# A change to a kernel

A Trainium2 kernel in raw Bass. Each change is traced through the code before it is run; then its result is given, and at the end why.

## The inputs

The reference program's inputs, by name, type and shape:

~~~text
L0_attn_a_x: float32 [16, 1024, 256]
L0_attn_a_W_in: float32 [256, 1024]
L0_attn_a_conv_w: float32 [512, 1, 4]
L0_attn_a_W_x: float32 [512, 32]
L0_attn_a_W_dt: float32 [16, 512]
L0_attn_a_b_dt: float32 [512]
L0_attn_a_W_Bp: float32 [16, 512]
L0_attn_a_D_param: float32 [512]
L0_attn_a_W_out: float32 [512, 256]
L0_attn_b_W_attn: float32 [256, 768]
L0_attn_b_b_attn: float32 [768]
L0_attn_b_W_proj: float32 [256, 256]
L0_attn_b_b_proj: float32 [256]
L0_ffn_weight: float32 [256, 256]
L0_ffn_bias: float32 [256]
~~~

## The kernel

This version passes the check below. Parts that the changes do not touch are left out, as marked.

~~~python
from contextlib import ExitStack
import concourse.bass as bass
import numpy as np
from concourse import mybir
F32 = mybir.dt.float32
BF16 = mybir.dt.bfloat16
FP8 = mybir.dt.float8e4
I32 = mybir.dt.int32
ALU = mybir.AluOpType
ACT = mybir.ActivationFunctionType
AX = mybir.AxisListType
P = 128
BANK = 512
T, D = 1024, 256
NT = T // P
NHALF = T // BANK
TPH = NT // NHALF
KC = D // P
DI, DS, TAPS = 512, 16, 4
NC = DI // P
NH, HS = 16, 16
GH = 4
NG = NH // GH
SLOTS = 6
STACK = SLOTS * HS
ROWS = STACK + 2
BLK = 32
NB = D // BLK
# ... lines 29 to 34 left out
RSQRT_SEED = 1597463007
NEWTON = 3
LN_SMALL = 8 + 3 * NEWTON + 1
# ... lines 38 to 56 stand in the diff
M_BANK = (4, 5)
Y_BANK = (2, 3)
F_BANK = (6, 7)
STEPS = {
# ... lines 61 to 67 stand in the diff
    "heads_turned": NT, "normalised": 2 * NT, "y_turned": NT, "y_ready": NT,
}
for _r in range(4):
    STEPS |= {f"ln{_r}": LN, f"turned{_r}": NU, f"feature_major{_r}": NU,
              f"branch{_r}": NU, f"residual{_r}": NU, f"bias_added{_r}": 1}
# ... lines 73 to 78 left out
def at(name, seq, k):
    return seq * STEPS[name] + CREDIT + k
def plan(*entries):
    slots = {}
    for first, per, stage, indices in entries:
        for n, index in enumerate(indices):
            slots.setdefault(first + n // per, []).append((stage, index))
# ... lines 86 to 114 stand in the diff
    parts_dram = nc.dram_tensor("parts_dram", (n_seq, 4, 3, P, T), BF16, kind="Internal").ap()
    with ExitStack() as ctx:
        def sb(name, shape, dt=F32):
            return ctx.enter_context(nc.sbuf_tensor(name, shape, dt))
        sem = {n: ctx.enter_context(nc.semaphore(n)) for n in STEPS}
# ... lines 120 to 131 left out
        conv_sb = sb("conv_sb", [P, NC, TAPS])
# ... lines 133 to 143 left out
        x_in = sb("x_in", [P, NT, D])
        x_mid = sb("x_mid", [P, NT, D])
        x_att = sb("x_att", [P, NT, D])
        norm = sb("norm", [P, 2 * NT * D])
# ... lines 148 to 153 left out
        stats = sb("stats", [P, NT, 6])
        small = sb("small", [P, 8, NT])
        qs = sb("qs", [P, 3, NT * NB])
        xc_pad = sb("xc_pad", [P, 2, TAPS - 1 + T])
        state_sb = xc_pad[0:2 * DS, 0, TAPS - 1:]
# ... lines 159 to 166 stand in the diff
        stacks = [sb("q_stack", [ROWS, 2 * GH, T], BF16), sb("k_stack", [ROWS, 2 * GH, T], BF16)]
        q_stack, k_stack = stacks
        v_aug = sb("v_aug", [P, NT, NH, HS + 1])
        m_part = sb("m_part", [P, 2, GH, NT])
        m_all = sb("m_all", [P, GH * NT])
# ... lines 172 to 174 left out
        ps = ctx.enter_context(nc.psum_tensor("ps", [P, 8, BANK], F32))
# ... lines 176 to 194 left out
        with nc.Block() as block:
# ... lines 196 to 223 left out
            def _(dve):
# ... lines 225 to 252 left out
                last = n[0]
# ... lines 254 to 257 left out
            def _(pe):
                pe.wait_ge(consts_made, 2)
                pe.wait_ge(prep, LAST_PREP)
                for k in range(KC):
                    for o in range(KC):
                        last = nc.tensor.transpose(ps[:, 0, k * D + o * P:k * D + (o + 1) * P],
                                                   xn[:, KC + o, k * P:(k + 1) * P], ident[:])
# ... lines 265 to 276 stand in the diff
                    sp.wait_ge(sem["bias_added2"], at("bias_added2", s, 0))
                    sp.wait_ge(sem["ln2"], at("ln2", s, 0))
                    sp.dma_start(x_in[:], x_view[s]).then_inc(sem["x_loaded"], 16)
                def parts(s, some):
                    for n in some:
                        for m, (name, k) in enumerate((("qk_read", 4 * n + 4), ("qk_mid", n + 1),
                                                       ("qk_rest", 2 * n + 2))):
                            sp.wait_ge(sem[name], at(name, s, k))
                            sp.dma_start(parts_dram[s, n, m], part[:, m, n % 2, :]
                                         ).then_inc(sem[f"parts_out{n}"], 16)
                def stack(s, g, reused=True):
                    if reused:
                        sp.wait_ge(sem["scores"], at("scores", s, (g - 1) * NSET * GH))
# ... lines 290 to 301 stand in the diff
                        sp.dma_start(q_stack[STACK + m:STACK + m + 1, g % 2 * GH:(g % 2 + 1) * GH, :],
                                     m_rows[m * GH * NT:(m + 1) * GH * NT, :]).then_inc(sem["max_rows"], 16)
                def store(s):
# ... lines 305 to 313 stand in the diff
                    stack(s, 2)
                    rows(s, 2)
                    stack(s, 3)
                    rows(s, 3)
                    if front:
# ... lines 319 to 333 left out
            def _(pe):
# ... lines 335 to 365 left out
                def in_proj(s, u):
                    if u == 0:
                        pe.wait_ge(sem["feature_major0"], at("feature_major0", s, NU))
                    if u >= 2:
                        pe.wait_ge(sem["in_proj_read"], at("in_proj_read", s, u - 1))
                    c, half = divmod(u, 2)
                    project(u, w_in_sb[:, :, c * P:(c + 1) * P], half).then_inc(sem["in_proj"], 1)
                def state_in(s, _):
                    pe.wait_ge(sem["in_proj_read"], at("in_proj_read", s, 4 * NC))
                    pe.wait_ge(sem["u_ready"], at("u_ready", s, NC))
                    for c in range(NC):
                        for j in range(4):
                            last = nc.tensor.matmul(ps[32 * j:32 * j + 2 * DS, F_BANK[0], 0:T // 4],
                                                    w_x_sb[:, c, :], u_sb[:, c, j * T // 4:(j + 1) * T // 4],
                                                    start=c == 0, stop=c == NC - 1)
                    last.then_inc(sem["state_proj"], 1)
                def state_out(s, v):
                    c, half = divmod(v, 2)
                    if v == 0:
                        pe.wait_ge(sem["state_ready"], at("state_ready", s, 4))
                    else:
                        pe.wait_ge(sem["dt_exp"], at("dt_exp", s, v))
                        was = (f"ub{(v - 1) % 2}", (v - 1) // 2)
                        pe.wait_ge(sem["scan"], at("scan", s, SCAN_AT[was]))
                    for which, name in ((0, "dt_proj"), (1, "b_proj")):
                        nc.tensor.matmul(ps[:, F_BANK[which], :], w_state[:, which, c * P:(c + 1) * P],
                                         state_sb[:, half * BANK:(half + 1) * BANK],
# ... lines 393 to 399 stand in the diff
                def ffn(r):
                    def unit(s, u):
                        if u == 0:
                            pe.wait_ge(sem[f"feature_major{r}"], at(f"feature_major{r}", s, NU))
# ... lines 404 to 407 left out
                def qk(s, u):
                    n, half = divmod(u, 2)
                    if u == 0:
                        pe.wait_ge(sem["feature_major2"], at("feature_major2", s, NU))
                    if u >= 2:
                        pe.wait_ge(sem["qk_read"], at("qk_read", s, 2 * (u - 1)))
# ... lines 414 to 418 left out
                            pe.wait_ge(sem["qk_read"], at("qk_read", s, 16))
# ... lines 420 to 422 left out
                fns = {f"turn{r}": turn(r) for r in range(4)} | {"ffn1": ffn(1), "ffn3": ffn(3)} | {
                    "in_proj": in_proj, "state_in": state_in, "state_out": state_out,
                    "out_proj": out_proj, "qk": qk}
                def max_unit(s, g, i):
# ... lines 427 to 432 left out
                    last = nc.tensor.matmul(ps[:, bank, 0:hi - lo],
                                            q_stack[0:STACK, h, qt * P:(qt + 1) * P],
                                            k_stack[0:STACK, h, lo:hi], start=True, stop=not diagonal)
                    if diagonal:
                        last = nc.tensor.matmul(ps[:, bank, hi - lo - P:hi - lo], ident_h[:], mask_qk[:],
# ... lines 438 to 444 stand in the diff
                def max_turn(s, g):
                    u = g * (NMU + 1) + NMU
                    pe.wait_ge(sem["max_steps"], at("max_steps", s, g * MAX_STEPS + NMU + 3))
                    nc.tensor.transpose(ps[:, M_BANK[u % 2], 0:P // 2].bitcast(BF16),
                                        m_split[:].rearrange("p a m -> p (a m)"),
                                        ident_h[:]).then_inc(sem["max_scores"], 1)
                def score(s, g, i, j):
                    half, kb = SETS[i]
                    e = (g * NSET + i) * GH + j
                    q0 = max(kb * P, half * BANK)
                    w = (half + 1) * BANK - q0
                    pe.wait_ge(sem["probs"], at("probs", s, e - 2))
                    h, bank = g % 2 * GH + j, E_BANK[e % 3]
                    diagonal = q0 == kb * P
                    last = nc.tensor.matmul(ps[:, bank, 0:w], k_stack[:, h, kb * P:(kb + 1) * P],
                                            q_stack[:, h, q0:q0 + w], start=True, stop=not diagonal)
                    if diagonal:
                        last = nc.tensor.matmul(ps[:, bank, 0:P], ident_h[:], mask_kq[:],
                                                start=False, stop=True)
                    last.then_inc(sem["scores"], 1)
                def weigh(s, g, i):
                    half, kb = SETS[i]
                    e = (g * NSET + i) * GH
                    q0 = max(kb * P, half * BANK) - half * BANK
                    pe.wait_ge(sem["probs"], at("probs", s, e + GH))
                    if kb == 0:
                        pe.wait_ge(sem["heads_read"], at("heads_read", s, g * NHALF + half))
                        if i == 0 and g == 0:
                            pe.wait_ge(sem["v_ready"], at("v_ready", s, NU))
                    for j in range(GH):
                        last = nc.tensor.matmul(ps[32 * j:32 * j + HS + 1, W_BANK, q0:BANK],
                                                v_aug[:, kb, g * GH + j, :],
                                                prob[:, (e + j) % PROBS, 0:BANK - q0],
                                                start=kb == 0, stop=i == HALF_END[half])
                    last.then_inc(sem["weighted"], 1)
                def heads_out(s):
                    for t in range(NT + 2):
# ... lines 482 to 490 left out
                        if 0 <= t - 1 < NT:
# ... lines 492 to 495 left out
                            for k in range(KC):
                                last = nc.tensor.transpose(ps[:, Y_BANK[v % 2], k * P:(k + 1) * P],
                                                           y_norm[:, v % 2, k * P:(k + 1) * P], ident[:])
                            last.then_inc(sem["y_turned"], 1)
                        if t - 2 >= 0:
# ... lines 501 to 504 left out
                            for k in range(KC):
                                last = nc.tensor.matmul(ps[:, F_BANK[v % 2], 0:D], y_t[:, v % 2, k, :],
                                                        w_proj_sb[:, k, :], start=k == 0, stop=k == KC - 1)
                            last.then_inc(sem["branch2"], 1)
                def body(s, back=True, front=True):
                    for g in range(NG):
                        nxt = (s, g + 1) if g + 1 < NG else (s + 1, 0)
# ... lines 512 to 535 stand in the diff
                body(0, back=False)
# ... lines 537 to 544 stand in the diff
                    def unit(s, u):
                        act.wait_ge(sem[f"turned{r}"], at(f"turned{r}", s, u + 1))
                        nc.scalar.activation(xn_t[:, :, 2 * u * P:2 * (u + 1) * P],
                                             ps[:, F_BANK[u % 2], :].rearrange("p (k t) -> p k t", k=KC),
                                             ACT.Identity).then_inc(sem[f"feature_major{r}"], 1)
                    return unit
                def in_proj_read(s, u):
                    c, half = divmod(u, 2)
                    act.wait_ge(sem["in_proj"], at("in_proj", s, u + 1))
                    if c < NC:
                        act.wait_ge(sem["conv"], at("conv", s, (c - 1) * TAPS))
# ... lines 556 to 558 left out
                    nc.scalar.activation(dst, ps[:, F_BANK[u % 2], :],
                                         ACT.Identity).then_inc(sem["in_proj_read"], 1)
                def silu_u(s, c):
                    act.wait_ge(sem["conv"], at("conv", s, (c + 1) * TAPS))
                    nc.scalar.activation(u_sb[:, c, :], u_sb[:, c, :], ACT.Silu).then_inc(sem["u_ready"], 1)
                def silu_z(s, c):
                    act.wait_ge(sem["in_proj_read"], at("in_proj_read", s, 2 * (NC + c) + 2))
                    nc.scalar.activation(z_sb[:, c, :], z_sb[:, c, :], ACT.Silu).then_inc(sem["z_ready"], 1)
# ... lines 567 to 579 stand in the diff
                    act.wait_ge(sem["qk_proj"], at("qk_proj", s, u + 1))
                    if n >= 2:
                        act.wait_ge(sem[f"parts_out{n - 2}"], at(f"parts_out{n - 2}", s, 48))
                    bias = (n % 2) * KC + n // 2
                    cols = slice(half * BANK, (half + 1) * BANK)
                    for dst in (rest[:, n % 2, cols], part[:, 0, n % 2, cols]):
                        nc.scalar.activation(dst, ps[:, F_BANK[u % 2], :], ACT.Identity,
                                             bias=b_qk[:, bias:bias + 1],
                                             scale=1.0 if n % 2 else HS ** -0.5).then_inc(sem["qk_read"], 1)
                fns = {f"feature_major{r}": feature_major(r) for r in range(4)} | {
# ... lines 590 to 595 left out
                def body(s, back=True, front=True):
                    for g in range(NG):
                        for i in range(NSET):
                            half, kb = SETS[i]
                            w = (half + 1) * BANK - max(kb * P, half * BANK)
                            for j in range(GH):
                                e = (g * NSET + i) * GH + j
                                act.wait_ge(sem["scores"], at("scores", s, e + 1))
                                act.wait_ge(sem["weighted"], at("weighted", s, e // GH - 1))
                                nc.scalar.activation(prob[:, e % PROBS, 0:w], ps[:, E_BANK[e % 3], 0:w],
                                                     ACT.Exp).then_inc(sem["probs"], 1)
                            if i - 1 == HALF_END[0]:
# ... lines 608 to 614 stand in the diff
                        if t >= 2:
                            act.wait_ge(sem["branch2"], at("branch2", s, t - 1))
# ... lines 617 to 630 stand in the diff
                    pool.wait_ge(sem[f"ln{r}"], at(f"ln{r}", s, LN))
                    if r == 2:
                        pool.wait_ge(sem["residual2"], at("residual2", s, 0))
                    nc.gpsimd.tensor_tensor(dst[:], src[:], bias[:].unsqueeze(1).to_broadcast([P, NT, D]),
                                            ALU.add).then_inc(sem[f"bias_added{r}"], 1)
                def front_pieces(s):
                    add_bias(s, 1, x_in, x_in, b_ffn_bc)
                    for n in range(4):
                        pool.wait_ge(sem["qk_read"], at("qk_read", s, 4 * n + 4))
                        nc.gpsimd.tensor_tensor(rest[:, n % 2, :], rest[:, n % 2, :], part[:, 0, n % 2, :],
                                                ALU.subtract).then_inc(sem["qk_rest"], 1)
                        pool.wait_ge(sem["qk_mid"], at("qk_mid", s, n + 1))
# ... lines 643 to 653 left out
            def _(dve):
# ... lines 655 to 660 left out
                def stats_of(r):
                    def piece(s, _):
                        if r == 0:
                            dve.wait_ge(sem["x_loaded"], at("x_loaded", s, 16))
# ... lines 665 to 670 stand in the diff
                            k[0] += 1
                            ln_step(s, r, k[0], inst, wait)
                        step(nc.vector.tensor_tensor(mean, m0, m1, ALU.add), wait=False)
                        step(nc.vector.tensor_tensor(dev, m0, m1, ALU.subtract), wait=False)
                        step(nc.vector.tensor_tensor(var, v0, v1, ALU.add))
# ... lines 676 to 682 left out
                        for _n in range(NEWTON):
                            step(nc.vector.tensor_tensor(a, y, y, ALU.mult))
                            step(nc.vector.scalar_tensor_tensor(a, a, -0.5, var, ALU.mult, ALU.mult))
                            step(nc.vector.scalar_tensor_tensor(y, a, 1.5, y, ALU.add, ALU.mult))
                        step(nc.vector.tensor_scalar(mean, mean, 0.5, None, ALU.mult))
# ... lines 688 to 697 stand in the diff
                                    wait=t == NT - 1)
                    return piece
                def quant_of(r):
                    def piece(s, half):
                        k = [half * QZ]
                        def step(inst, wait=True):
                            k[0] += 1
                            inst.then_inc(sem[f"quant{r}"], 1)
                            if wait:
                                dve.wait_ge(sem[f"quant{r}"], at(f"quant{r}", s, k[0]))
                        tiles = slice(half * TPH, (half + 1) * TPH)
                        cols = slice(half * TPH * NB, (half + 1) * TPH * NB)
                        v = xn[:, tiles, :].rearrange("p t (b e) -> p (t b) e", e=BLK)
                        q = x_q[:, tiles, :].rearrange("p t (b e) -> p (t b) e", e=BLK)
                        sc, rc, sd = (qs[:, i, cols] for i in range(3))
                        wide = [P, TPH * NB, BLK]
                        step(nc.vector.tensor_reduce(sc, v, axis=AX.X, op=ALU.max, apply_absolute_value=True))
                        step(nc.vector.tensor_scalar(sc, sc, 1.0 / FP6_MAX, SCALE_MIN, ALU.mult, ALU.max))
                        step(nc.vector.reciprocal(rc, sc))
                        step(nc.vector.tensor_scalar(sd, sc, DENORM, None, ALU.mult), wait=False)
                        step(nc.vector.scalar_tensor_tensor(q, v, 1.0 / DENORM, rc.unsqueeze(2).to_broadcast(wide),
                                                            ALU.mult, ALU.mult, saturate=False))
                        dve.sem_inc(rounded, 1)
                        step(nc.vector.tensor_tensor(v, q, sd.unsqueeze(2).to_broadcast(wide), ALU.mult),
                             wait=False)
                    return piece
                def add_of(r):
                    def piece(s, u):
                        x = source[r]
                        if u == 0 and r % 2:
                            dve.wait_ge(sem[f"bias_added{r}"], at(f"bias_added{r}", s, 1))
                        dve.wait_ge(sem[f"branch{r}"], at(f"branch{r}", s, u + 1))
                        nc.vector.tensor_tensor(x[:, 2 * u:2 * u + 2, :], x[:, 2 * u:2 * u + 2, :],
                                                ps[:, F_BANK[u % 2], :].rearrange("p (a d) -> p a d", a=2),
                                                ALU.add).then_inc(sem[f"residual{r}"], 1)
# ... lines 733 to 743 stand in the diff
                                                       ALU.mult, ALU.add).then_inc(sem["conv"], 1)
                def state_ready(s, _):
                    dve.wait_ge(sem["state_proj"], at("state_proj", s, 1))
                    for j in range(4):
# ... lines 748 to 773 stand in the diff
                    dve.wait_ge(sem["scan"], at("scan", s, SCAN_AT["skip", c]))
                    if c == 0:
                        dve.wait_ge(sem["z_ready"], at("z_ready", s, NC))
                    nc.vector.tensor_tensor(u, ub, z_sb[:, c, :], ALU.mult).then_inc(sem["scan"], 1)
# ... lines 778 to 786 stand in the diff
                    for u in range(NU):
                        dve.wait_ge(sem["v_proj"], at("v_proj", s, u + 1))
                        for b in range(2):
                            inst = nc.vector.tensor_tensor(
                                v_aug[:, 2 * u + b, :, 0:HS],
# ... lines 792 to 794 left out
                def max_units(s, g, first, last):
                    for i in range(first, last):
                        j, qt, seg = MAX_UNITS[i]
                        u = g * (NMU + 1) + i
                        dve.wait_ge(sem["max_scores"], at("max_scores", s, u + 1))
                        w = min((seg + 1) * BANK, (qt + 1) * P) - seg * BANK
                        nc.vector.tensor_reduce(m_part[:, seg, j, qt:qt + 1], ps[:, M_BANK[u % 2], 0:w],
                                                axis=AX.X, op=ALU.max, negate=True
                                                ).then_inc(sem["max_steps"], 1)
                def max_split(s, g):
                    k = g * MAX_STEPS + NMU
                    dve.wait_ge(sem["max_steps"], at("max_steps", s, k))
                    nc.vector.tensor_tensor(m_all[:], m_part[:, 0].rearrange("p j t -> p (j t)"),
                                            m_part[:, 1].rearrange("p j t -> p (j t)"),
                                            ALU.min).then_inc(sem["max_steps"], 1)
                    dve.wait_ge(sem["max_steps"], at("max_steps", s, k + 1))
                    nc.vector.tensor_copy(m_split[:, 0, :], m_all[:]).then_inc(sem["max_steps"], 1)
                    dve.wait_ge(sem["max_steps"], at("max_steps", s, k + 2))
                    nc.vector.tensor_tensor(m_split[:, 1, :], m_all[:], m_split[:, 0, :],
                                            ALU.subtract).then_inc(sem["max_steps"], 1)
                def max_out(s, g):
                    u = g * (NMU + 1) + NMU
                    dve.wait_ge(sem["max_scores"], at("max_scores", s, u + 1))
                    dve.wait_ge(sem["max_rows"], at("max_rows", s, 32 * g))
                    nc.vector.tensor_copy(m_rows[:], ps[0:2 * GH * NT, M_BANK[u % 2], 0:P // 2].bitcast(BF16)
                                          ).then_inc(sem["max_steps"], 1)
                def heads_out(s):
                    dve.wait_ge(sem["bias_added2"], at("bias_added2", s, 1))
                    dve.wait_ge(sem["x_stored"], at("x_stored", s, 0))
                    for t in range(NT + 2):
                        if t < NT:
# ... lines 826 to 831 left out
                            nc.vector.tensor_tensor(y_norm[:, t % 2, :].rearrange("p (h d) -> p h d", d=HS),
                                                    heads[:, :, 0:HS],
                                                    rec[:, t % 2, :].unsqueeze(2).to_broadcast([P, NH, HS]),
                                                    ALU.mult).then_inc(sem["normalised"], 1)
                        if t >= 2:
                            v = t - 2
                            dve.wait_ge(sem["branch2"], at("branch2", s, v + 1))
                            nc.vector.tensor_tensor(x_att[:, v, :], x_mid[:, v, :], ps[:, F_BANK[v % 2], 0:D],
                                                    ALU.add).then_inc(sem["residual2"], 1)
                    dve.wait_ge(sem["residual2"], at("residual2", s, NT))
                def body(s, back=True, front=True):
# ... lines 843 to 860 stand in the diff
                values(0)
                body(0, back=False)
# ... lines 863 to 873 stand in the diff
_INPUTS = ["L0_attn_a_x", "L0_attn_a_W_in", "L0_attn_a_conv_w", "L0_attn_a_W_x", "L0_attn_a_W_dt",
           "L0_attn_a_b_dt", "L0_attn_a_W_Bp", "L0_attn_a_D_param", "L0_attn_a_W_out",
           "L0_attn_b_W_attn", "L0_attn_b_b_attn", "L0_attn_b_W_proj", "L0_attn_b_b_proj",
           "L0_ffn_weight", "L0_ffn_bias"]
def kernel(**inputs):
# ... lines 879 to 881 left out
    arrays, args = {}, []
    for name in _INPUTS:
        a = np.ascontiguousarray(inputs[name])
        arrays[f"in_{name}"] = a
        args.append(nc.dram_tensor(f"in_{name}", a.shape, mybir.dt.from_np(a.dtype), kind="ExternalInput").ap())
    shape = inputs["L0_attn_a_x"].shape
    args.append(nc.dram_tensor("out", shape, F32, kind="ExternalOutput").ap())
    build_program(nc, *args)
    return run_bass_kernel_spmd(nc, [arrays], core_ids=[0]).results[0]["out"]
~~~

## The check

Each version is built for the chip and then run in the instruction-level simulator with its race detector on. The run must end, and the outputs must be finite and agree with the reference within bounds. A version can fail by a data race, a semaphore race, a deadlock, NaN or inf, wrong values, a read of memory that it has not written, or a refusal by the build. The simulator fills memory that was never written with NaN and refuses most reads of bytes that still belong to an earlier tile.

## Change 1, to the kernel above

~~~diff
--- before.py
+++ after.py
@@ -38,19 +38,17 @@
 LN = NT + LN_SMALL + NT
 QZ = 6
 NU = NT // 2
-SCAN_CHUNK = ("ub0", "ub1", "cap", "clip", "decay", "scan", "skip", "gate")
-SCAN_PLAN = [("early", 0), ("early", 1), ("late", 0), ("early", 2), ("late", 1), ("early", 3), ("late", 2),
-             ("late", 3)]
-SCAN_ORDER = [(what, c) for when, c in SCAN_PLAN
-              for what in (SCAN_CHUNK[:3] if when == "early" else SCAN_CHUNK[3:])]
-SCAN_AT = {what: n + 1 for n, what in enumerate(SCAN_ORDER)}
+SCAN_STEPS = {"early": ("ub0", "ub1", "cap"), "late": ("clip", "decay", "scan"), "gate": ("skip", "gate")}
+SCAN_LIST = [("early", c) for c in range(NC)] + [(what, c) for c in range(NC) for what in ("late", "gate")]
+SCAN_AT = {what: n + 1 for n, what in enumerate((what, c) for when, c in SCAN_LIST
+                                                for what in SCAN_STEPS[when])}
 MAX_UNITS = [(j, qt, seg) for j in range(GH) for qt in range(NT) for seg in range(qt // TPH + 1)]
 NMU = len(MAX_UNITS)
 MAX_STEPS = NMU + 4
 SETS = [(half, kb) for half in range(NHALF) for kb in range(TPH * (half + 1))]
 NSET = len(SETS)
 HALF_END = [max(i for i, v in enumerate(SETS) if v[0] == h) for h in range(NHALF)]
-MAX_SETS = (1, 9), (1, 9), (1, 9), (4, 11)
+MAX_SETS = (0, 10), (0, 10), (0, 10), (6, 12)
 PROBS = 8
 E_BANK = (0, 1, 2)
 W_BANK = 3
@@ -61,7 +59,7 @@
     "x_loaded": 16, "x_stored": 16,
     "in_proj": 4 * NC, "in_proj_read": 4 * NC, "conv": NC * TAPS, "u_ready": NC, "z_ready": NC,
     "state_proj": 1, "state_ready": 4,
-    "dt_proj": 2 * NC, "b_proj": 2 * NC, "dt_exp": 2 * NC, "dt_log": NC, "scan": len(SCAN_ORDER),
+    "dt_proj": 2 * NC, "b_proj": 2 * NC, "dt_exp": 2 * NC, "dt_log": NC, "scan": len(SCAN_AT),
     "qk_proj": 8, "qk_read": 16, "qk_rest": 8, "qk_mid": 4, "v_proj": NU, "v_ready": NU,
     "max_scores": NG * (NMU + 1), "max_steps": NG * MAX_STEPS, "max_rows": NG * 32,
     "scores": NG * NSET * GH, "probs": NG * NSET * GH, "weighted": NG * NSET, "heads_read": NG * NHALF,
@@ -86,29 +84,30 @@
     return slots
 NSLOT = NG * NSET
 PE_PLAN = plan(
-    (3, 2, "turn3", range(NU)), (5, 2, "ffn3", range(NU)),
-    (7, 2, "turn0", range(NU)), (9, 2, "in_proj", range(4 * NC)), (17, 1, "state_in", [0]),
-    (18, 2, "state_out", range(4)), (21, 2, "state_out", [4, 5]), (23, 2, "state_out", [6, 7]),
-    (26, 2, "out_proj", range(NU)),
-    (29, 2, "turn1", range(NU)), (31, 2, "ffn1", range(NU)),
-    (34, 2, "turn2", range(NU)), (36, 3, "qk", range(8)))
+    (4, 2, "turn3", range(NU)), (6, 2, "ffn3", range(NU)),
+    (8, 2, "turn0", range(NU)), (10, 3, "in_proj", range(4 * NC)), (17, 1, "state_in", [0]),
+    (18, 2, "state_out", range(8)),
+    (27, 2, "out_proj", range(NU)),
+    (32, 2, "turn1", range(NU)), (34, 2, "ffn1", range(NU)),
+    (37, 2, "turn2", range(NU)), (39, 3, "qk", range(8)))
 ACT_PLAN = plan(
-    (3, 2, "feature_major3", range(NU)),
-    (7, 2, "feature_major0", range(NU)), (9, 2, "in_proj_read", range(4 * NC)),
-    (14, 4, "silu_u", range(NC)), (17, 4, "silu_z", range(NC)),
-    (18, 2, "exp_dt", range(4)), (20, 1, "log_dt", [0]), (21, 2, "exp_dt", [4, 5]),
-    (22, 1, "log_dt", [1]), (23, 2, "exp_dt", [6, 7]), (24, 2, "log_dt", [2, 3]),
-    (29, 2, "feature_major1", range(NU)), (34, 2, "feature_major2", range(NU)),
-    (36, 3, "qk_read", range(8)))
+    (4, 2, "feature_major3", range(NU)),
+    (8, 2, "feature_major0", range(NU)), (10, 3, "in_proj_read", range(4 * NC)),
+    (16, 4, "silu_u", range(NC)), (16, 4, "silu_z", range(NC)),
+    (18, 2, "exp_dt", range(8)), (22, 4, "log_dt", range(NC)),
+    (32, 2, "feature_major1", range(NU)), (37, 2, "feature_major2", range(NU)),
+    (39, 3, "qk_read", range(8)))
 DVE_PLAN = plan(
-    (0, 1, "stats3", [0]), (1, 1, "apply3", [0]), (2, 1, "quant3", range(2)),
-    (4, 1, "stats0", [0]), (5, 1, "apply0", [0]), (6, 2, "add3", range(NU)),
-    (10, 1, "conv", range(NC)), (17, 1, "state_ready", [0]),
-    (18, 1, "scan", range(len(SCAN_PLAN))),
-    (26, 2, "add0", range(NU)), (28, 1, "stats1", [0]), (28, 1, "apply1", [0]), (28, 1, "quant1", range(2)),
-    (31, 2, "add1", range(NU)), (33, 1, "stats2", [0]), (33, 1, "apply2", [0]),
-    (36, 1, "qk_mid", range(4)))
-BACK = ("stats3", "apply3", "quant3", "turn3", "feature_major3", "ffn3", "add3")
+    (0, 1, "stats3", [0]), (1, 1, "rsqrt3", [0]), (1, 2, "apply3", range(2)), (2, 1, "quant3", range(2)),
+    (4, 1, "stats0", [0]), (5, 1, "rsqrt0", [0]), (6, 2, "add3", range(NU)), (7, 2, "apply0", range(2)),
+    (11, 2, "conv", range(2 * NC)), (17, 1, "state_ready", [0]),
+    (18, 1, "early", range(NC)), (23, 1, "late", range(NC)), (23, 1, "gate", range(NC)),
+    (27, 2, "add0", range(NU)), (29, 1, "stats1", [0]), (29, 1, "rsqrt1", [0]), (29, 2, "apply1", range(2)),
+    (30, 1, "quant1", range(2)),
+    (34, 2, "add1", range(NU)), (36, 1, "stats2", [0]), (36, 1, "rsqrt2", [0]), (36, 2, "apply2", range(2)),
+    (39, 1, "qk_mid", range(4)))
+BACK = ("stats3", "rsqrt3", "apply3", "quant3", "turn3", "feature_major3", "ffn3", "add3")
+BEHIND = ("state_out", "add3", "state_ready", "early", "add0", "add1", "qk_mid")
 def build_program(nc, x, w_in, conv_w, w_x, w_dt, b_dt, w_bp, d_param, w_out,
                   w_attn, b_attn, w_proj, b_proj, w_ffn, b_ffn, out):
     n_seq = x.shape[0]
@@ -159,8 +158,9 @@
         work = sb("work", [P, 12 * T])
         u_sb = work[:, 0:4 * T].rearrange("p (c t) -> p c t", c=NC)
         z_sb = work[:, 4 * T:8 * T].rearrange("p (c t) -> p c t", c=NC)
-        dt_sb = work[:, 8 * T:10 * T].rearrange("p (c t) -> p c t", c=2)
-        ub_sb = work[:, 10 * T:12 * T].rearrange("p (c t) -> p c t", c=2)
+        dt_sb = [work[:, (8 + c) * T:(9 + c) * T] for c in range(2)] + [norm[:, c * T:(c + 1) * T] for c in range(2)]
+        ub_sb = [work[:, (10 + c) * T:(11 + c) * T] for c in range(2)] + [norm[:, (2 + c) * T:(3 + c) * T]
+                                                                          for c in range(2)]
         rest = work[:, 4 * T:6 * T].rearrange("p (c t) -> p c t", c=2)
         part = work[:, 6 * T:9 * T].bitcast(BF16).rearrange("p (s c t) -> p s c t", s=3, c=2)
         heads_sb = sb("heads_sb", [P, NG, T])
@@ -265,12 +265,15 @@
                 last.then_inc(prep_pe, 1)
         with nc.Block() as block:
             def pieces(table, slot, fns, s, back, front):
-                for stage, i in table.get(slot, ()):
-                    if stage in BACK:
-                        if back:
-                            fns[stage](s - 1, i)
-                    elif front:
-                        fns[stage](s + 1, i)
+                found = [(stage, fns[stage], s - 1 if stage in BACK else s + 1, i)
+                         for stage, i in table.get(slot, ()) if (back if stage in BACK else front)]
+                return [f[1:] for f in found if f[0] not in BEHIND], [f[1:] for f in found if f[0] in BEHIND]
+            def alone(table, fns, s, back, front):
+                for slot in range(NSLOT):
+                    found = [(fns[stage], s - 1 if stage in BACK else s + 1, i)
+                             for stage, i in table.get(slot, ()) if (back if stage in BACK else front)]
+                    for fn, *args in found:
+                        fn(*args)
             @block.sync
             def _(sp):
                 def load_x(s):
@@ -290,12 +293,14 @@
                     for qk in range(2):
                         n = g // 2 * 2 + qk
                         sp.wait_ge(sem[f"parts_out{n}"], at(f"parts_out{n}", s, 48))
-                        for slot in range(SLOTS):
-                            which = ((0, 0, 0, 1, 1, 2), (0, 1, 2, 0, 1, 0))[qk][slot]
-                            rows = parts_dram[s, n, which, g % 2 * GH * HS:(g % 2 + 1) * GH * HS, :]
-                            sp.dma_start(
-                                stacks[qk][slot * HS:(slot + 1) * HS, g % 2 * GH:(g % 2 + 1) * GH, :],
-                                rows.rearrange("(h d) t -> d h t", d=HS)).then_inc(sem[f"stack_in{g}"], 16)
+                        for slot, part_no, count in ((0, 0, 3), (3, 1 - qk, 2), (5, 2 - 2 * qk, 1)):
+                            for m in range(count):
+                                which = part_no if qk == 0 else m
+                                rows = parts_dram[s, n, which, g % 2 * GH * HS:(g % 2 + 1) * GH * HS, :]
+                                rows = rows.rearrange("(h d) t -> d h t", d=HS)
+                                sp.dma_start(
+                                    stacks[qk][(slot + m) * HS:(slot + m + 1) * HS, g % 2 * GH:(g % 2 + 1) * GH, :],
+                                    rows).then_inc(sem[f"stack_in{g}"], 16)
                 def rows(s, g):
                     sp.wait_ge(sem["max_steps"], at("max_steps", s, (g + 1) * MAX_STEPS))
                     for m in range(2):
@@ -305,9 +310,9 @@
                     sp.wait_ge(sem["residual3"], at("residual3", s, NU))
                     sp.dma_start(out_view[s], x_att[:]).then_inc(sem["x_stored"], 16)
                 def body(s, back=True, front=True):
+                    stack(s, 1)
                     if front:
                         load_x(s + 1)
-                    stack(s, 1)
                     if back:
                         store(s - 1)
                     rows(s, 1)
@@ -393,7 +398,7 @@
                                          start=True, stop=True).then_inc(sem[name], 1)
                 def out_proj(s, u):
                     if u == 0:
-                        pe.wait_ge(sem["scan"], at("scan", s, len(SCAN_ORDER)))
+                        pe.wait_ge(sem["scan"], at("scan", s, len(SCAN_AT)))
                     if u >= 2:
                         pe.wait_ge(sem["residual0"], at("residual0", s, u - 1))
                     tile_pair(u, u_sb, w_out_sb, NC).then_inc(sem["branch0"], 1)
@@ -438,7 +443,7 @@
                                                 start=False, stop=True)
                     last.then_inc(sem["max_scores"], 1)
                 def max_group(s, g, first, last):
-                    if first == 0:
+                    if first == 0 and last > 0:
                         pe.wait_ge(sem[f"stack_in{g}"], at(f"stack_in{g}", s, STEPS[f"stack_in{g}"]))
                     for i in range(first, last):
                         max_unit(s, g, i)
@@ -512,24 +517,27 @@
                         for i in range(NSET):
                             if i == 0:
                                 pe.wait_ge(sem["max_rows"], at("max_rows", s, 32 * (g + 1)))
-                            n0, n1 = max_share(g, i)
-                            for j in range(GH):
-                                score(s, g, i, j)
-                                a, b = n0 + (n1 - n0) * j // GH, n0 + (n1 - n0) * (j + 1) // GH
-                                if b > a and (g + 1 < NG or front):
-                                    max_group(*nxt, a, b)
+                            work = [(score, s, g, i, j) for j in range(GH)]
                             if i == MAX_SETS[g][1] and (g + 1 < NG or front):
-                                max_turn(*nxt)
+                                work.append((max_turn, *nxt))
                             if g or i:
-                                weigh(s, *divmod(g * NSET + i - 1, NSET))
-                            pieces(PE_PLAN, g * NSET + i, fns, s, back, front)
+                                work.append((weigh, s, *divmod(g * NSET + i - 1, NSET)))
+                            spread, behind = pieces(PE_PLAN, g * NSET + i, fns, s, back, front)
+                            work += spread
+                            for m, (fn, *args) in enumerate(work):
+                                fn(*args)
+                                if g + 1 < NG or front:
+                                    max_group(*nxt, *max_share(g, i, m, len(work)))
+                            for fn, *args in behind:
+                                fn(*args)
                     weigh(s, NG - 1, NSET - 1)
                     if front:
+                        if MAX_SETS[-1][1] == NSET:
+                            max_turn(s + 1, 0)
                         values(s + 1)
                         pe.wait_ge(sem["v_ready"], at("v_ready", s + 1, NU))
                     heads_out(s)
-                for slot in range(NSLOT):
-                    pieces(PE_PLAN, slot, fns, -1, False, True)
+                alone(PE_PLAN, fns, -1, False, True)
                 max_group(0, 0, 0, NMU)
                 max_turn(0, 0)
                 values(0)
@@ -537,8 +545,7 @@
                 with pe.Fori(1, n_seq - 1) as s:
                     body(s)
                 body(n_seq - 1, front=False)
-                for slot in range(NSLOT):
-                    pieces(PE_PLAN, slot, fns, n_seq, True, False)
+                alone(PE_PLAN, fns, n_seq, True, False)
             @block.scalar
             def _(act):
                 def feature_major(r):
@@ -567,13 +574,11 @@
                 def exp_dt(s, v):
                     c, half = divmod(v, 2)
                     act.wait_ge(sem["dt_proj"], at("dt_proj", s, v + 1))
-                    if c >= 2:
-                        act.wait_ge(sem["scan"], at("scan", s, SCAN_AT["scan", c - 2]))
-                    nc.scalar.activation(dt_sb[:, c % 2, half * BANK:(half + 1) * BANK], ps[:, F_BANK[0], :],
+                    nc.scalar.activation(dt_sb[c][:, half * BANK:(half + 1) * BANK], ps[:, F_BANK[0], :],
                                          ACT.Exp, bias=b_dt_sb[:, c:c + 1]).then_inc(sem["dt_exp"], 1)
                 def log_dt(s, c):
                     act.wait_ge(sem["scan"], at("scan", s, SCAN_AT["cap", c]))
-                    nc.scalar.activation(dt_sb[:, c % 2, :], dt_sb[:, c % 2, :], ACT.Ln,
+                    nc.scalar.activation(dt_sb[c], dt_sb[c], ACT.Ln,
                                          bias=one[:]).then_inc(sem["dt_log"], 1)
                 def qk_read(s, u):
                     n, half = divmod(u, 2)
@@ -608,7 +613,9 @@
                                 read_heads(s, g, 0)
                             if i == 0 and g:
                                 read_heads(s, g - 1, 1)
-                            pieces(ACT_PLAN, g * NSET + i, fns, s, back, front)
+                            spread, behind = pieces(ACT_PLAN, g * NSET + i, fns, s, back, front)
+                            for fn, *args in spread + behind:
+                                fn(*args)
                     read_heads(s, NG - 1, 1)
                     for t in range(NT):
                         act.wait_ge(sem["y_turned"], at("y_turned", s, t + 1))
@@ -617,14 +624,12 @@
                         nc.scalar.activation(y_t[:, t % 2, :, :],
                                              ps[:, Y_BANK[t % 2], 0:D].rearrange("p (k t) -> p k t", k=KC),
                                              ACT.Identity).then_inc(sem["y_ready"], 1)
-                for slot in range(NSLOT):
-                    pieces(ACT_PLAN, slot, fns, -1, False, True)
+                alone(ACT_PLAN, fns, -1, False, True)
                 body(0, back=False)
                 with act.Fori(1, n_seq - 1) as s:
                     body(s)
                 body(n_seq - 1, front=False)
-                for slot in range(NSLOT):
-                    pieces(ACT_PLAN, slot, fns, n_seq, True, False)
+                alone(ACT_PLAN, fns, n_seq, True, False)
             @block.gpsimd
             def _(pool):
                 def add_bias(s, r, dst, src, bias):
@@ -665,6 +670,9 @@
                         for t in range(NT):
                             ln_step(s, r, t + 1, nc.vector.bn_stats(stats[:, t, :], source[r][:, t, :]),
                                     wait=t == NT - 1)
+                    return piece
+                def rsqrt_of(r):
+                    def piece(s, _):
                         m0, v0, m1, v1 = (stats[:, :, i] for i in (1, 2, 4, 5))
                         k = [NT]
                         def step(inst, wait=True):
@@ -688,10 +696,10 @@
                         assert k[0] == NT + LN_SMALL
                     return piece
                 def apply_of(r):
-                    def piece(s, _):
-                        for was, seq in ((3, s - 2),) if r == 0 else ():
-                            dve.wait_ge(sem[f"turned{was}"], at(f"turned{was}", seq, NU))
-                        for t in range(NT):
+                    def piece(s, half):
+                        if r == 0 and half == 0:
+                            dve.wait_ge(sem["turned3"], at("turned3", s - 2, NU))
+                        for t in range(half * TPH, (half + 1) * TPH):
                             ln_step(s, r, LN,
                                     nc.vector.tensor_scalar(xn[:, t, :], source[r][:, t, :], mean[:, t:t + 1],
                                                             y[:, t:t + 1], ALU.subtract, ALU.mult),
@@ -733,11 +741,13 @@
                         if u == NU - 1:
                             dve.wait_ge(sem[f"residual{r}"], at(f"residual{r}", s, NU))
                     return piece
-                def conv(s, c):
-                    dve.wait_ge(sem["in_proj_read"], at("in_proj_read", s, 2 * c + 2))
-                    nc.vector.tensor_scalar(u_sb[:, c, :], xc_pad[:, c % 2, 0:T], conv_sb[:, c, 0:1], None,
-                                            ALU.mult).then_inc(sem["conv"], 1)
-                    for j in range(1, TAPS):
+                def conv(s, n):
+                    c, second = divmod(n, 2)
+                    if not second:
+                        dve.wait_ge(sem["in_proj_read"], at("in_proj_read", s, 2 * c + 2))
+                        nc.vector.tensor_scalar(u_sb[:, c, :], xc_pad[:, c % 2, 0:T], conv_sb[:, c, 0:1], None,
+                                                ALU.mult).then_inc(sem["conv"], 1)
+                    for j in (2, 3) if second else (1,):
                         dve.wait_ge(sem["conv"], at("conv", s, c * TAPS + j))
                         nc.vector.scalar_tensor_tensor(u_sb[:, c, :], xc_pad[:, c % 2, j:j + T],
                                                        conv_sb[:, c, j:j + 1], u_sb[:, c, :],
@@ -748,26 +758,25 @@
                         nc.vector.tensor_copy(state_sb[:, j * T // 4:(j + 1) * T // 4],
                                               ps[32 * j:32 * j + 2 * DS, F_BANK[0], 0:T // 4]
                                               ).then_inc(sem["state_ready"], 1)
-                def scan(s, n):
-                    when, c = SCAN_PLAN[n]
-                    dt, ub, u = dt_sb[:, c % 2, :], ub_sb[:, c % 2, :], u_sb[:, c, :]
-                    if when == "early":
-                        for half in range(2):
-                            cols = slice(half * BANK, (half + 1) * BANK)
-                            dve.wait_ge(sem["b_proj"], at("b_proj", s, 2 * c + half + 1))
-                            if c >= 2 and half == 0:
-                                dve.wait_ge(sem["scan"], at("scan", s, SCAN_AT["gate", c - 2]))
-                            nc.vector.tensor_tensor(ub[:, cols], u[:, cols], ps[:, F_BANK[1], :],
-                                                    ALU.mult).then_inc(sem["scan"], 1)
-                        dve.wait_ge(sem["dt_exp"], at("dt_exp", s, 2 * c + 2))
-                        nc.vector.tensor_scalar(dt, dt, 1e9, None, ALU.min).then_inc(sem["scan"], 1)
-                        return
+                def early(s, c):
+                    dt, ub, u = dt_sb[c], ub_sb[c], u_sb[:, c, :]
+                    for half in range(2):
+                        cols = slice(half * BANK, (half + 1) * BANK)
+                        dve.wait_ge(sem["b_proj"], at("b_proj", s, 2 * c + half + 1))
+                        nc.vector.tensor_tensor(ub[:, cols], u[:, cols], ps[:, F_BANK[1], :],
+                                                ALU.mult).then_inc(sem["scan"], 1)
+                    dve.wait_ge(sem["dt_exp"], at("dt_exp", s, 2 * c + 2))
+                    nc.vector.tensor_scalar(dt, dt, 1e9, None, ALU.min).then_inc(sem["scan"], 1)
+                def late(s, c):
+                    dt, ub = dt_sb[c], ub_sb[c]
                     dve.wait_ge(sem["dt_log"], at("dt_log", s, c + 1))
                     nc.vector.tensor_scalar(dt, dt, 1.0, 1e-4, ALU.min, ALU.max).then_inc(sem["scan"], 1)
                     dve.wait_ge(sem["scan"], at("scan", s, SCAN_AT["clip", c]))
                     nc.vector.tensor_scalar(dt, dt, -1.0, 1.0, ALU.mult, ALU.add).then_inc(sem["scan"], 1)
                     dve.wait_ge(sem["scan"], at("scan", s, SCAN_AT["decay", c]))
                     nc.vector.tensor_tensor_scan(ub, dt, ub, 0.0, ALU.mult, ALU.add).then_inc(sem["scan"], 1)
+                def gate(s, c):
+                    ub, u = ub_sb[c], u_sb[:, c, :]
                     dve.wait_ge(sem["scan"], at("scan", s, SCAN_AT["scan", c]))
                     nc.vector.scalar_tensor_tensor(ub, u, d_sb[:, c:c + 1], ub,
                                                    ALU.mult, ALU.add).then_inc(sem["scan"], 1)
@@ -778,9 +787,9 @@
                 def qk_mid(s, n):
                     dve.wait_ge(sem["qk_rest"], at("qk_rest", s, 2 * n + 1))
                     nc.vector.tensor_copy(part[:, 1, n % 2, :], rest[:, n % 2, :]).then_inc(sem["qk_mid"], 1)
-                fns = {"conv": conv, "state_ready": state_ready, "scan": scan, "qk_mid": qk_mid}
+                fns = {"conv": conv, "state_ready": state_ready, "early": early, "late": late, "gate": gate, "qk_mid": qk_mid}
                 for r in range(4):
-                    fns |= {f"stats{r}": stats_of(r), f"apply{r}": apply_of(r), f"add{r}": add_of(r),
+                    fns |= {f"stats{r}": stats_of(r), f"rsqrt{r}": rsqrt_of(r), f"apply{r}": apply_of(r), f"add{r}": add_of(r),
                             f"quant{r}": quant_of(r)}
                 def values(s):
                     dve.wait_ge(sem["weighted"], at("weighted", s, 0))
@@ -843,18 +852,25 @@
                     for g in range(NG):
                         nxt = (s, g + 1) if g + 1 < NG else (s + 1, 0)
                         for i in range(NSET):
-                            if g + 1 < NG or front:
-                                max_units(*nxt, *max_share(g, i))
-                                if i == MAX_SETS[g][1] - 1:
-                                    max_split(*nxt)
-                                if i == MAX_SETS[g][1]:
-                                    max_out(*nxt)
-                            pieces(DVE_PLAN, g * NSET + i, fns, s, back, front)
+                            work, behind = pieces(DVE_PLAN, g * NSET + i, fns, s, back, front)
+                            if i == MAX_SETS[g][1] and (g + 1 < NG or front):
+                                work.insert(0, (max_out, *nxt))
+                            for m in range(len(work) + 1):
+                                if g + 1 < NG or front:
+                                    max_units(*nxt, *max_share(g, i, m, len(work) + 1))
+                                if m < len(work):
+                                    fn, *args = work[m]
+                                    fn(*args)
+                            for fn, *args in behind:
+                                fn(*args)
+                            if i == MAX_SETS[g][1] - 1 and (g + 1 < NG or front):
+                                max_split(*nxt)
                     if front:
+                        if MAX_SETS[-1][1] == NSET:
+                            max_out(s + 1, 0)
                         values(s + 1)
                     heads_out(s)
-                for slot in range(NSLOT):
-                    pieces(DVE_PLAN, slot, fns, -1, False, True)
+                alone(DVE_PLAN, fns, -1, False, True)
                 max_units(0, 0, 0, NMU)
                 max_split(0, 0)
                 max_out(0, 0)
@@ -863,11 +879,11 @@
                 with dve.Fori(1, n_seq - 1) as s:
                     body(s)
                 body(n_seq - 1, front=False)
-                for slot in range(NSLOT):
-                    pieces(DVE_PLAN, slot, fns, n_seq, True, False)
-def max_share(g, i):
+                alone(DVE_PLAN, fns, n_seq, True, False)
+def max_share(g, i, m, parts):
     first, last = MAX_SETS[g]
-    return tuple(NMU * min(max(k - first, 0), last - first) // (last - first) for k in (i, i + 1))
+    ends = [min(max((i - first) * parts + k, 0), (last - first) * parts) for k in (m, m + 1)]
+    return tuple(NMU * k // ((last - first) * parts) for k in ends)
 def max_step_of(u):
     g, i = divmod(u, NMU + 1)
     return g * MAX_STEPS + (i + 1 if i < NMU else MAX_STEPS)
~~~

### Trace

1. Hunks, in order.
   - Scan tables: `SCAN_STEPS`, `SCAN_LIST` and `SCAN_AT` replace the old scan order, and `MAX_SETS` becomes (0,10) three times and (6,12).
   - `STEPS["scan"]` becomes `len(SCAN_AT)`.
   - The PE, ACT and DVE plans get new slots, with `rsqrt`, halved `apply`, halved `conv`, `early`/`late`/`gate`, and `BEHIND`.
   - `dt_sb` and `ub_sb` become lists of four, with chunks 2 and 3 in `norm`.
   - `pieces` returns two lists, and `alone` serves prologue and epilogue.
   - SP: the stack loop is regrouped and `stack(s, 1)` moves before `load_x`.
   - PE: `max_group` guard, interleaved body, late `max_turn`.
   - ACT: `exp_dt` loses a scan wait, and `log_dt` uses the lists.
   - DVE: split pieces, interleaved body, `max_split`/`max_out` moved.
   - `max_share` takes `m, parts`.

2. Scan counts. Four `early` give 4×3 = 12 increments, and four `late` plus `gate` give 4×(3+2) = 20, total 32 as before (8×4). Keys are `(what, c)`: ub0,0 = 1, cap,0 = 3, cap,3 = 12, clip,0 = 13, gate,0 = 17, gate,3 = 32. DVE issues early 0..3 in slots 18..21, then late c and gate c in slots 23..26. In a shared slot the late entry stands first in the plan, so issue order matches the numbering. `out_proj` waits for 32.

3. Does chunk 2 or 3 collide in `norm` (4096 words = 4T)? `exp_dt` v=4 writes `norm[:, 0:BANK]` after `dt_proj` reaches 5. That PE instruction follows `turn0` and all `in_proj` on PE, and the Trainium skill's TensorE page says matmuls complete in program order. So earlier PE reads of `xn` or `xn_t` are finished whichever half holds which. `early` c=2 waits `b_proj` at 5, with the same effect. ACT's earlier `feature_major0` writes precede `in_proj` through its wait.
   After the scan, `apply1` (slot 29) is on DVE behind all gates, and ACT's last `log_dt` was awaited through `dt_log`. The out-projection waited for scan = 32 before `residual0` could advance. The aliases are dead by then.

4. The removed wait in `exp_dt` protected reuse of `dt_sb[c % 2]`. Chunk 2 no longer reuses chunk 0. The F bank is guarded in `state_out` by `dt_exp` at v and by `SCAN_AT[was]`: v=1 waits 1, v=2 waits 2, v=3 waits 4, v=7 waits 10. These name the `b_proj` reads exactly.

5. The in-place chain keeps its waits. `clip` follows `dt_log`, `decay` waits clip, the scan waits decay, `skip` waits scan, and `gate` waits skip. Conv second half waits `c * TAPS + 2`, then +3, and the first half waits +1. Every RAW has its wait.

6. LN split: `stats` ends with a wait on its last tile, `rsqrt` starts at `k = [NT]`, and its final `mean` step waits by default. stats0 (slot 4), rsqrt0 (5), apply0 (both halves in 7) have no other rsqrt between. `apply0` half 0 waits `turned3` at `s - 2`; with s passed as body+1 this is the back sequence, turned in slots 4 and 5. Quant1 runs in 30 and 31, turn1 in 32.

7. Shares. NMU = 4×(4+8) = 48. A slot's ends are `NMU*(i-first)*parts // ((last-first)*parts)`, so PE and DVE agree at slot edges for any `parts`. Slot 0, PE, parts 4: first share 48·1/40 = 1. In slot 12 PE has 8 parts, and the first share is 0..0, which the `last > 0` guard skips; the next is 0..1 and waits. For g=0..2 shares end after i=9, split closes slot i=9, and turn and out come in i=10. For g=3 they end after i=11, and turn and out follow the loop in both queues.

8. Can interleaving deadlock? A DVE piece must not need PE work stuck behind a max unit DVE has not consumed.
   Slot 12 is the tight one. PE `in_proj` u=8 waits `in_proj_read` 7, ACT u=6 waits `conv` 8, and DVE conv n=2,3 make it. DVE has 3 parts and needs units up to 48·2/30 = 3 before conv n=3. PE at u=8 is m=7, having issued 48·7/80 = 4. Conv n=2 waits `in_proj_read` 4, made in slot 11. No cycle.
   Slot 11 has no max work: ACT u=4 waits `conv` 4 from DVE slot 11, whose conv 0 waits read 2 of slot 10.

9. Behind pieces: in slot 18 PE issues scores and max units first, then `state_out`, and DVE finishes its shares before `early`. Slot 17 puts `state_in` in the spread and `state_ready` behind. ACT `log_dt` (22) waits cap,3 of slot 21, and `late` 0 (23) waits ACT of 22. `ffn3` u=3 in slot 7 waits residual 2, from add3 in slot 6. `out_proj` u=3 in slot 28 waits residual 2 from slot 27. Closed.

10. SP: slots for qk=0 are parts 0,0,0,1,1,2 and for qk=1 0,1,2,0,1,0, the same tables, still 12 DMAs = 192. `stack(s,1)` waits only earlier parts and the previous sequence's scores, so PE's slot 0 wait is met. `load_x` still precedes `store(s-1)`, which waits slot 7; `rows(s,1)` then takes slot 10's `max_out`, needed in slot 12.

11. Slot 42: PE's first unit of the next sequence waits `stack_in0`. DVE puts `qk_mid` 3 behind that slot's max units. Would SP need `qk_mid` 4 before `stack(s+1, 0)`? Of the `parts_out` semaphores the stack itself waits only for `parts_out0` and `parts_out1`, whose mids are slots 39 and 40. The SP call order is in lines left out. `parts(s, some)` takes a subset, which permits parts 0 and 1, stack 0, then 2 and 3; all four first would form a cycle. The printed lines do not show one.

12. M bank after the late turn: turn u=48 uses bank 4, and DVE reads it in `max_out` before `values`. Bank uses inside `values` and the start of `heads_out` are left out. The old turn in slot 47 had no printed order against them either, so nothing printed fails here.

13. Forecast: no printed fault. The riskiest new access is ACT writing `dt_sb[2]` in `norm`, closed by `act.wait_ge(sem["dt_proj"], at("dt_proj", s, v + 1))` on PE's in-order stream. The residual risk is a hang at slot 42, depending on the unseen SP order. A pass is expected.

Verdict before the run: it passes the check (chance of passing: 77 in 100).

### Result

The version passed the check.

## Why change 1 passed

A near version failed with a data race:

~~~text
RaceCondition: Single-core race (core 0)
READ(x_in) without proper synchronization with prior op WRITE(x_in) which is DVE instruction #539, but this READ is only synchronized with DVE instructions through #538.
Prior Instruction I-10732 : DVE TensorTensor wait:S[branch1]>=37 out=[dt.float32@x_in_set:[[2048, 128], [1, 512]]] in=[dt.float32@x_in_set:[[2048, 128], [1, 512]], dt.float32@ps_set+3072:[[4096, 128], [1, 512]]] op=AluOpType.add  update:S[residual1]++1
Current Instruction I-10739 : DVE BNStats out=[dt.float32@stats_set:[[48, 128], [1, 6]]] in=[dt.float32@x_in_set:[[2048, 128], [1, 256]]]  update:S[ln2]++1
~~~

From that version to this one (the hunks that bear on the fault; 11 others are left out):

~~~diff
--- before.py
+++ after.py
@@ -88,27 +87,24 @@
     (4, 2, "turn3", range(NU)), (6, 2, "ffn3", range(NU)),
     (8, 2, "turn0", range(NU)), (10, 3, "in_proj", range(4 * NC)), (17, 1, "state_in", [0]),
-    (18, 2, "state_out", range(4)), (21, 2, "state_out", [4, 5]), (23, 2, "state_out", [6, 7]),
-    (26, 2, "out_proj", range(NU)),
-    (30, 2, "turn1", range(NU)), (32, 2, "ffn1", range(NU)),
-    (35, 2, "turn2", range(NU)), (37, 3, "qk", range(8)))
+    (18, 2, "state_out", range(8)),
+    (27, 2, "out_proj", range(NU)),
+    (32, 2, "turn1", range(NU)), (34, 2, "ffn1", range(NU)),
+    (37, 2, "turn2", range(NU)), (39, 3, "qk", range(8)))
 ACT_PLAN = plan(
     (4, 2, "feature_major3", range(NU)),
     (8, 2, "feature_major0", range(NU)), (10, 3, "in_proj_read", range(4 * NC)),
-    (15, 4, "silu_u", range(NC)), (17, 4, "silu_z", range(NC)),
-    (18, 2, "exp_dt", range(4)), (20, 1, "log_dt", [0]), (21, 2, "exp_dt", [4, 5]),
-    (22, 1, "log_dt", [1]), (23, 2, "exp_dt", [6, 7]), (24, 2, "log_dt", [2, 3]),
-    (30, 2, "feature_major1", range(NU)), (35, 2, "feature_major2", range(NU)),
-    (37, 3, "qk_read", range(8)))
+    (16, 4, "silu_u", range(NC)), (16, 4, "silu_z", range(NC)),
+    (18, 2, "exp_dt", range(8)), (22, 4, "log_dt", range(NC)),
+    (32, 2, "feature_major1", range(NU)), (37, 2, "feature_major2", range(NU)),
+    (39, 3, "qk_read", range(8)))
 DVE_PLAN = plan(
     (0, 1, "stats3", [0]), (1, 1, "rsqrt3", [0]), (1, 2, "apply3", range(2)), (2, 1, "quant3", range(2)),
     (4, 1, "stats0", [0]), (5, 1, "rsqrt0", [0]), (6, 2, "add3", range(NU)), (7, 2, "apply0", range(2)),
     (11, 2, "conv", range(2 * NC)), (17, 1, "state_ready", [0]),
-    (18, 1, "early", [0, 1]), (20, 1, "late", [0]), (20, 1, "gate", [0]), (21, 1, "early", [2]),
-    (22, 1, "late", [1]), (22, 1, "gate", [1]), (23, 1, "early", [3]), (24, 1, "late", [2]),
-    (24, 1, "gate", [2]), (25, 1, "late", [3]), (25, 1, "gate", [3]),
-    (26, 2, "add0", range(NU)), (28, 1, "stats1", [0]), (28, 1, "rsqrt1", [0]), (28, 2, "apply1", range(2)),
-    (28, 1, "quant1", range(2)),
-    (32, 2, "add1", range(NU)), (33, 1, "stats2", [0]), (34, 1, "rsqrt2", [0]), (34, 2, "apply2", range(2)),
-    (37, 1, "qk_mid", range(4)))
+    (18, 1, "early", range(NC)), (23, 1, "late", range(NC)), (23, 1, "gate", range(NC)),
+    (27, 2, "add0", range(NU)), (29, 1, "stats1", [0]), (29, 1, "rsqrt1", [0]), (29, 2, "apply1", range(2)),
+    (30, 1, "quant1", range(2)),
+    (34, 2, "add1", range(NU)), (36, 1, "stats2", [0]), (36, 1, "rsqrt2", [0]), (36, 2, "apply2", range(2)),
+    (39, 1, "qk_mid", range(4)))
 BACK = ("stats3", "rsqrt3", "apply3", "quant3", "turn3", "feature_major3", "ffn3", "add3")
 BEHIND = ("state_out", "add3", "state_ready", "early", "add0", "add1", "qk_mid")
~~~

The tightest point is the handover from `add1` to `stats2`. `pieces` splits each slot in two: `add1` is in `BEHIND`, `stats2` is not, so within one slot `stats2` is issued first. The only wait covering all the adds is at `if u == NU - 1`, for `residual{r}` at NU.

In the near version, `(32, 2, "add1", range(NU))` put u=2,3 in slot 33, with `(33, 1, "stats2", [0])`. `stats2` therefore ran before u=2,3 and before that wait. The message fits: the prior `TensorTensor` writes `x_in` from offset 0, 512 elements, from ps+3072 (bank 6), which is u=0. The `BNStats` updating `ln2` reads its first 256 with nothing ordering the pair.

Here `(34, 2, "add1", range(NU))` fills slots 34 and 35, and `(36, 1, "stats2", [0])` follows a slot later, after the wait. `add0` (27, 28) and `stats1` (29) stand likewise.

The deciding rule, in line with the message and the Trainium skill's VectorE page: between two VectorE instructions a read after a write needs a wait or an explicit drain, program order being insufficient. The added wrong order, `stats2` ahead of u=2,3, follows from the code; the message names only the u=0 pair.

On a chip. No chip run of this version is shown, and a pass in the simulator leaves that open.

The trace in hindsight. The forecast was right. The handover that broke the near version was never traced: step 6 covers stats to rsqrt to apply, and step 9 names `add3` and `add0`-fed waits but not `add1` against `stats2`. Steps 2 to 5 do close the other real risk, the scan chunks moved into `norm`, on counts that recompute (32 steps, clip 13, gate 17, v=7 waiting 10). Step 3 rests partly on the left-out definitions of `xn` and `xn_t`, step 9's `ffn3` residual wait on left-out lines, step 11 on the unseen SP order, and step 12 on the unseen banks of `values`. The pass settles the slot 42 hang doubt and the late-turn bank doubt for the simulator.

To carry over. When a schedule splits each slot into work issued first and work issued behind, check that no consumer issued first shares a slot with the last piece of its producer issued behind on the same engine, since the only covering wait may sit in that piece.
